# A change to a kernel

A Trainium2 kernel in raw Bass. Each change is traced through the code before it is run; then its result is given, and at the end why.

## The inputs

From the reference program:

~~~python
kernel_name = 'mk_adj_resnorm_d4_adj_r2_55eff1'
~~~

The reference program's inputs, by name, type and shape:

~~~text
x: float32 [128, 128, 256]
adj: float32 [128, 128, 128]
L0_gnn_W1: float32 [512, 256]
L0_gnn_b1: float32 [512]
L0_gnn_gamma: float32 [512]
L0_gnn_beta: float32 [512]
L0_gnn_W2: float32 [256, 512]
L0_gnn_b2: float32 [256]
L1_gnn_W: float32 [256, 512]
L2_gnn_W1: float32 [256, 256]
L2_gnn_b1: float32 [256]
L2_gnn_W2: float32 [256, 256]
L2_gnn_b2: float32 [256]
L2_gnn_W3: float32 [256, 256]
L2_gnn_b3: float32 [256]
L3_gnn_kernel: float32 [256, 256]
~~~

## The kernel

This version passes the check below. Parts that the changes do not touch are left out, as marked.

~~~python
from contextlib import ExitStack
import concourse.bass as bass
from concourse import mybir
F32 = mybir.dt.float32
F32R = mybir.dt.float32r
ALU = mybir.AluOpType
ACT = mybir.ActivationFunctionType
AX_X = mybir.AxisListType.X
LN_EPS = 1e-5
DEG_EPS = 1e-6
TINY = 1.1754944e-38
BANK = dict(R0=1, R1=0, Ax2=0, Tr=0, GP=4, H1=1, Gx=1, XAB=2, AXB=2, TK=2, H2=0, xT=4, P=4,
            H2W=6, H1W=6, G=(5, 7), AP3=7, Ax3=7, W2=2, BW=3)
BANKS = 8
BANK_OF = {
    ('G', 0): (2, 3), ('W2', 0): 0, ('Tr', 0): 1, ('G', 1): (4, 5), ('Gx', 0): 6, ('BW', 0): 7, ('R0', 0): 2,
    ('G', 2): (0, 1), ('Tr', 1): 3, ('R1', 0): 6, ('Gx', 1): 4, ('P', 0): 5, ('R0', 1): 2, ('Tr', 2): 4,
    ('R1', 1): 7, ('Gx', 2): 0, ('G', 3): (1, 2), ('P', 1): 5, ('GP', 0): 7, ('Tr', 3): 2, ('R1', 2): 3,
    ('xT', 0): 0, ('G', 4): (4, 5), ('XAB', 0): 6, ('GP', 1): 0, ('R0', 3): 3, ('AXB', 0): 4, ('P', 2): 6,
    ('Tr', 4): 1, ('xT', 1): 2, ('R1', 3): 3, ('XAB', 1): 4, ('P', 3): 2, ('H1', 0): 6, ('AXB', 1): 4,
    ('Gx', 4): 7, ('H1W', 0): 0, ('GP', 2): 6, ('H2', 0): 4, ('R0', 4): 5, ('R1', 4): 7, ('xT', 2): 1,
    ('G', 5): (2, 3), ('H2W', 0): 4, ('GP', 3): 6, ('H1', 1): 5, ('XAB', 2): 0, ('H1W', 1): 4, ('Tr', 5): 5,
    ('H2', 1): 7, ('P', 4): 0, ('H2W', 1): 4, ('Gx', 5): 2, ('Ax2', 2): 3, ('xT', 3): 5, ('TK', 0): 6,
    ('H1', 2): 2, ('XAB', 3): 3, ('GP', 4): 6, ('H1W', 2): 5, ('AXB', 3): 0, ('H2', 2): 2, ('TK', 1): 3,
    ('R0', 61): 5, ('G', 62): (6, 7), ('H2W', 58): 3, ('AP3', 58): 1, ('Tr', 62): 2, ('Ax2', 59): 5,
    ('xT', 60): 6, ('Gx', 62): 7, ('H1', 59): 3, ('XAB', 60): 4, ('R0', 62): 0, ('R1', 62): 1,
    ('G', 63): (6, 7), ('P', 61): 2, ('AXB', 60): 4, ('Gx', 63): 7, ('H2', 59): 1, ('P', 62): 2,
    ('GP', 61): 6, ('H2W', 59): 4, ('R0', 63): 5, ('Ax3', 58): 1, ('xT', 61): 7, ('R1', 63): 6,
    ('AP3', 59): 4, ('GP', 62): 5, ('H1', 60): 7, ('AXB', 61): 0, ('TK', 58): 6, ('P', 63): 2,
    ('H1W', 60): 4, ('H2', 60): 7, ('Ax2', 61): 6, ('Ax3', 59): 0, ('xT', 62): 1, ('H2W', 60): 4,
    ('H1', 61): 5, ('XAB', 62): 6, ('GP', 63): 2, ('AP3', 60): 3, ('TK', 59): 1, ('H1W', 61): 5,
    ('AXB', 62): 6, ('H2W', 61): 1, ('AXB', 63): 4, ('Ax3', 60): 0, ('Ax2', 62): 6, ('H1', 62): 2,
    ('TK', 60): 3, ('H1W', 62): 1, ('H2', 62): 4, ('Ax3', 61): 5, ('H1', 63): 6, ('H2W', 62): 2,
    ('TK', 61): 7, ('H1W', 63): 3, ('AP3', 62): 1, ('H2W', 63): 4, ('Ax3', 62): 6, ('AP3', 63): 5,
    ('TK', 63): 3,
}
FIRST, LAST = 7, 62
MASKED = 60
def build(nc, x, adjT, w1T, w2T, wab, v1, v2, v3, wk, columns, rows, eye, out):
    NP, C, GP_, D = x.shape
    DH = w1T.shape[2]
    KD, KH = D // C, DH // C
    assert (C, GP_, D, DH) == (128, 2, 256, 512) and NP % 2 == 0 and NP > 8
    with ExitStack() as ctx:
        def sb(name, shape, dt=F32):
            return ctx.enter_context(nc.sbuf_tensor(name, [C, *shape], dt))
        def hi_lo(name, shape):
            return [sb(f"{name}_hi", shape, F32R), sb(f"{name}_lo", shape, F32R)]
        def sem(name):
            return ctx.enter_context(nc.semaphore(name))
        psum = ctx.enter_context(nc.psum_tensor("psum", [C, BANKS, 512], F32))
        w2g = sb("w2g", [KH, D])
        w1T_s, w2c_s = hi_lo("w1T", [KD, DH]), hi_lo("w2c", [KH, D + 2])
        wab_s, wk_s = hi_lo("wab", [KD, 2 * D]), hi_lo("wk", [KD, D])
        v_s = [hi_lo(f"v{j}", [KD, D]) for j in range(3)]
        columns_s, rows_b = sb("columns", [3 * KH + 2 * KD]), sb("rows", [2, D])
        gamma_c, beta_c, b1_c = (columns_s[:, j * KH:(j + 1) * KH] for j in range(3))
        c1_c, c2_c = (columns_s[:, 3 * KH + j * KD:3 * KH + (j + 1) * KD] for j in range(2))
        b2half, c3_b = sb("b2half", [D]), rows_b[:, 1]
        beta_b, w2mean, betaW = sb("beta_b", [KH, C]), sb("w2mean", [D]), sb("betaW", [D])
        ones, ident = sb("ones", [C]), sb("ident", [C])
        eps_c = sb("eps_c", [1])
        RING = 4
        x_in = sb("x_in", [RING, 2, D])
        at_in = sb("at_in", [RING, 2, C])
        HT = sb("HT", [2, C], F32R)
        ht_count, be = sb("ht_count", [2]), sb("be", [2])
        be_inv, be_r, be_rest = sb("be_inv", [2]), sb("be_r", [2], F32R), sb("be_rest", [2])
        BH = sb("BH", [2, 2 * C + 2], F32R)
        dn_max, dn_inv, dinv = sb("dn_max", [2]), sb("dn_inv", [2]), sb("dinv", [2])
        Gl, Gd = sb("Gl", [2, C]), sb("Gd", [2, C])
        dinv_row = nc.dram_tensor("dinv_row", (C, 2), F32, kind="Internal").ap()
        dinv_b = sb("dinv_b", [C, 2])
        GT = [sb(f"GT{b}", [2, C]) for b in range(2)]
        GT_s = [hi_lo(f"GT{b}", [2, C]) for b in range(2)]
# ... lines 76 to 82 stand in the diff
        A = [hi_lo(f"A{b}", [2, C]) for b in range(RING)]
        A_f = [sb(f"A{b}_f", [2, C]) for b in range(RING)]
        degm, rdeg = sb("degm", [2]), sb("rdeg", [2])
        x1 = [sb(f"x1{b}", [2, D]) for b in range(2)]
        x1T = hi_lo("x1T", [KD, 2, C])
        xa, xbw = sb("xa", [2, D]), hi_lo("xbw", [2, D + 2])
        x2, x2c = sb("x2", [2, D]), [sb(f"x2c{b}", [2, D]) for b in range(2)]
        ax2 = hi_lo("ax2", [KD, 2, C])
        h1_f, h1_s, h1w = sb("h1_f", [KD, 2, C]), hi_lo("h1", [KD, 2, C]), sb("h1w", [2, D])
        h2_f, h2_s, h2w = sb("h2_f", [KD, 2, C]), hi_lo("h2", [KD, 2, C]), hi_lo("h2w", [2, D])
        x3 = sb("x3", [2, D])
        nz, nz_count, mask = sb("nz", [2, D]), sb("nz_count", [2]), sb("mask", [2])
        ax3 = hi_lo("ax3", [KD, 2, C])
        tk = sb("tk", [2, D])
        x4 = [sb(f"x4{b}", [2, D]) for b in range(2)]
        w1T_f = r_f[:].rearrange("p (k a) g c -> p k (a g c)", k=KD)
        wab_f = [h1_f[:].rearrange("p m g c -> p (m g c)"), h2_f[:].rearrange("p m g c -> p (m g c)")]
        v_f, wk_f = [x3[:], x4[0][:], x4[1][:]], tk[:]
        class Norm:
            def __init__(self, name, sums=True, lag=0, moments=None):
                if sums:
                    self.s = sb(f"{name}_s", [2, D])
                self.st, self.pad, self.lag = sb(f"{name}_st", [2, 6]), sb(f"{name}_pad", [1]), lag
                self.moments = sb(f"{name}_mv", [2, 2])
                if moments is not None:
                    self.in_psum = psum[:, moments, 0:4].rearrange("p (g t) -> p g t", g=2)
                self.std, self.rstd = sb(f"{name}_std", [2]), sb(f"{name}_rstd", [2])
                self.shift, self.shifted = sb(f"{name}_shift", [2]), sem(f"{name}_shifted")
                self.summed, self.stats = sem(f"{name}_summed"), sem(f"{name}_stats")
                self.varied, self.rooted = sem(f"{name}_varied"), sem(f"{name}_rooted")
                self.inverted, self.done = sem(f"{name}_inverted"), sem(f"{name}_done")
            def mv(self, p):
                return self.in_psum if self.lag and FIRST <= p + self.lag < LAST else self.moments
        n1, n2 = Norm("n1", sums=False), Norm("n2", lag=2, moments=BANK["H1W"])
        n3, n4 = Norm("n3", lag=4, moments=BANK["AP3"]), Norm("n4", lag=5, moments=BANK["H1"])
        w2T_f = [n3.s[:], n4.s[:]]
        eye_loaded, columns_loaded, rows_loaded, w2_loaded = (
            sem(s) for s in ("eye_loaded", "columns_loaded", "rows_loaded", "w2_loaded"))
        wab_loaded = [sem(f"wab_loaded{j}") for j in range(2)]
        v_loaded = [sem(f"v_loaded{j}") for j in range(4)]
        w1_loaded = [sem(f"w1_loaded{j}") for j in range(2)]
        table_loaded = sem("table_loaded")
        consts_step, beta_made, w1_hi, w1_lo, w2_scaled, w2_step = (
            sem(s) for s in ("consts_step", "beta_made", "w1_hi", "w1_lo", "w2_scaled", "w2_step"))
        betaW_made, wab_hi, wab_lo, v_hi, v_lo, b2_made = (
            sem(s) for s in ("betaW_made", "wab_hi", "wab_lo", "v_hi", "v_lo", "b2_made"))
        x_loaded, at_loaded = ([sem(f"{name}_loaded{j}") for j in range(RING)] for name in ("x", "at"))
        stored = [sem(f"stored{j}") for j in range(2)]
        pe_did = {s: sem(f"pe_{s}") for s in BANK}
        ht_made, ht_counted, be_max, be_made, be_hi, be_lo, bh_high, bh_made = (
            sem(s) for s in ("ht_made", "ht_counted", "be_max", "be_made", "be_hi", "be_lo", "bh_high", "bh_made"))
        dn_step, dinv_made, gl_made, gd_made = (sem(s) for s in ("dn_step", "dinv_made", "gl_made", "gd_made"))
        dinv_stored, dinv_spread = sem("dinv_stored"), sem("dinv_spread")
        w_hi, w_lo, gt_made, gx_hi, gx_lo = (sem(s) for s in ("w_hi", "w_lo", "gt_made", "gx_hi", "gx_lo"))
# ... lines 137 to 142 stand in the diff
        gt_hi, gt_lo = sem("gt_hi"), sem("gt_lo")
        a_hi, a_lo, a_copied = sem("a_hi"), sem("a_lo"), sem("a_copied")
        x1T_hi, x1T_lo = sem("x1T_hi"), sem("x1T_lo")
        xa_out, xbw_hi, xbw_lo = sem("xa_out"), sem("xbw_hi"), sem("xbw_lo")
        agg_made = sem("agg_made")
        x2c_made = sem("x2c_made")
        ax2_hi, ax2_lo = sem("ax2_hi"), sem("ax2_lo")
        h1_relu, h1_hi, h1_lo, h1w_out = (sem(s) for s in ("h1_relu", "h1_hi", "h1_lo", "h1w_out"))
        h2_relu, h2_hi, h2_lo, h2w_hi, h2w_lo = (sem(s) for s in ("h2_relu", "h2_hi", "h2_lo", "h2w_hi", "h2w_lo"))
        x3_nz, mask_made = sem("x3_nz"), sem("mask_made")
        tk_masked = sem("tk_masked")
        ax3_hi, ax3_lo, tk_relu = sem("ax3_hi"), sem("ax3_lo"), sem("tk_relu")
        def begun(pair):
            return pair >= 0
        def upto(pair):
            return min(pair, NP - 1) + 1
        def bank(stage, pair):
            return BANK_OF.get((stage, pair), BANK[stage])
        def in_loop(pair, lag):
            return FIRST <= pair + lag < LAST
        def spread(pair):
            return 16 * (pair - FIRST + 1)
        def turned(pair):
            return pair + 1 if pair < FIRST else FIRST + max(0, pair - LAST + 1)
        def inputs(p):
            return 16 * (p // RING + 1)
        def f(ap):
            return ap.bitcast(F32)
        def bc(ap, shape, axis):
            return ap.unsqueeze(axis).to_broadcast(shape)
        def low(e, dst, src, signal):
            return e.tensor_tensor(dst[1][:], src, f(dst[0][:]), ALU.subtract).then_inc(signal, 1)
        def low_r(e, p, h):
            e.wait_ge(r_hi[h], upto(p))
            if begun(p - 1):
                e.wait_ge(pe_did["P"], upto(p - 1))
            half = slice(2 * h, 2 * h + 2)
            e.tensor_tensor(r_s[1][:, half], r_f[:, half], f(r_s[0][:, half]), ALU.subtract).then_inc(r_lo[h], 1)
        def add_squares(e, p):
            e.wait_ge(sq_made, upto(p))
            if begun(p - 1):
                e.wait_ge(sq_sum, upto(p - 1))
            e.tensor_tensor(sq2[:], sq[:, 0:2], sq[:, 2:4], ALU.add).then_inc(sq_half, 1)
        def sum_squares(e, p):
            e.wait_ge(sq_half, upto(p))
            if begun(p - 1):
                e.wait_ge(pe_did["P"], upto(p - 1))
            e.tensor_tensor(sq1[:], sq2[:, 0], sq2[:, 1], ALU.add).then_inc(sq_sum, 1)
        def low_p(e, p):
            e.wait_ge(p_hi, upto(p))
            if begun(p - 1):
                e.wait_ge(pe_did["GP"], upto(p - 1))
            low(e, p_s, p_f[:], p_lo)
        def make_xb(e, p):
            e.wait_ge(b2_made, 1)
            e.wait_ge(x_loaded[p % RING], inputs(p))
            if begun(p - 1):
                e.wait_ge(n1.summed, upto(p - 1))
            e.tensor_tensor(xb[:], x_in[:, p % RING], bc(b2half[:], [C, 2, D], 1), ALU.add).then_inc(xb_made, 1)
# ... lines 202 to 212 left out
        def sum_n4(e, p):
            if p >= MASKED:
                e.wait_ge(tk_relu, upto(p))
                e.wait_ge(n4.done, upto(p - 1))
                e.tensor_tensor(n4.s[:], tk[:], x3[:], ALU.add).then_inc(n4.summed, 1)
            else:
                e.wait_ge(tk_masked, upto(p))
                e.tensor_tensor(n4.s[:], n4.s[:], x3[:], ALU.add).then_inc(n4.summed, 1)
        def low_w1(e, h):
            half = slice(h * 2 * C, (h + 1) * 2 * C)
# ... lines 223 to 240 left out
        def _(sp):
# ... lines 242 to 245 left out
            def input_free(p):
                sp.wait_ge(pe_did["Gx"], upto(p))
                sp.wait_ge(xb_made, upto(p))
                sp.wait_ge(pe_did["G"], upto(p))
# ... lines 250 to 259 left out
            def spread_dinv(p):
                sp.wait_ge(dinv_made, upto(p))
                if in_loop(p - 1, 0):
# ... lines 263 to 265 left out
                if in_loop(p - 1, 0):
                    sp.wait_ge(gt_made, upto(p - 1))
# ... lines 268 to 270 left out
            def load_w1(h):
                half = slice(h * 2 * C, (h + 1) * 2 * C)
# ... lines 273 to 278 left out
            def fill():
# ... lines 280 to 284 left out
                sp.dma_start(ident[:], eye).then_inc(eye_loaded, 16)
# ... lines 286 to 307 left out
            def body(n):
                if n + 2 < NP:
                    reload(n + 2)
                if n < LAST:
# ... lines 312 to 319 left out
        def _(pe):
            ALL = slice(None)
# ... lines 322 to 329 left out
                for t, ab in enumerate(terms):
                    a, b = ab
                    last = mm(o, a[state], b[1 - state], False, stop and t == len(terms) - 1)
                return last
            def part(s, *idx):
                return [s[0][idx], s[1][idx]]
            def cols(m):
                return slice(m * C, (m + 1) * C)
            def propagate_T(stage, p, state, adj):
                for m in range(KD):
                    for g in range(2):
                        last = mm(psum[:, bank(stage, p), (2 * m + g) * C:(2 * m + g + 1) * C],
                                  state[:, g, cols(m)], adj[:, g, :], True, True)
                last.then_inc(pe_did[stage], 1)
            def by_state(stage, p, stateT, w):
                return [(psum[:, bank(stage, p), g * D:(g + 1) * D],
                         [(part(stateT, ALL, m, g), part(w, ALL, m)) for m in range(KD)]) for g in range(2)]
            def G(p):
                pe.wait_ge(bh_made, upto(p))
                pe.wait_ge(w_lo, upto(p))
                for g in range(2):
                    last = mm(psum[:, bank("G", p)[g], 0:2 * C + 2], HT[:, g, :], BH[:, g, :], True, True)
                last.then_inc(pe_did["G"], 1)
            def Tr(p):
                if p == 0:
                    pe.wait_ge(eye_loaded, 16)
                pe.wait_ge(gd_made, upto(p))
                for g in range(2):
                    last = pe.transpose(psum[:, bank("Tr", p), cols(g)], Gd[:, g, :], ident[:])
                last.then_inc(pe_did["Tr"], 1)
            def Gx(p):
                pe.wait_ge(gt_made, upto(p))
                pe.wait_ge(x_loaded[p % RING], inputs(p))
                propagate_T("Gx", p, x_in[:, p % RING], GT[p % 2])
            def R(p, h):
                if p == 0:
                    pe.wait_ge(w1_lo, h + 1)
                outs = [(psum[:, bank(f"R{h}", p), (m % 2) * 2 * C:(m % 2 + 1) * 2 * C],
                         [(part(w1T_s, ALL, kk, cols(m)), part(gx, ALL, kk)) for kk in range(KD)])
                        for m in (2 * h, 2 * h + 1)]
                pe.wait_ge(gx_hi, upto(p))
                for j, (o, terms) in enumerate(outs):
                    early(o, terms, 0)
                    if j == 0:
                        pe.wait_ge(gx_lo, upto(p))
                    last = late(o, terms, 0)
                last.then_inc(pe_did[f"R{h}"], 1)
            def P(p, h):
                if p == 0 and h == 0:
                    pe.wait_ge(w2_step, 4)
                outs = [(psum[:, bank("P", p) + g, 0:D + 2],
                         [(part(r_s, ALL, m, g), part(w2c_s, ALL, m)) for m in (2 * h, 2 * h + 1)]) for g in range(2)]
                pe.wait_ge(r_hi[h], upto(p))
                for o, terms in outs:
                    early(o, terms, 1, start=h == 0)
                pe.wait_ge(r_lo[h], upto(p))
                for o, terms in outs:
# ... lines 387 to 392 stand in the diff
            def GP(p):
                outs = [(psum[:, bank("GP", p), g * D:(g + 1) * D],
                         [(part(GT_s[p % 2], ALL, g), part(p_s, ALL, g))]) for g in range(2)]
                pe.wait_ge(p_hi, upto(p))
                pe.wait_ge(gt_lo, upto(p))
                for j, (o, terms) in enumerate(outs):
                    early(o, terms, 0)
                    if j == 0:
                        pe.wait_ge(p_lo, upto(p))
                    last = late(o, terms, 0)
                last.then_inc(pe_did["GP"], 1)
            def xT(p):
                pe.wait_ge(n1.done, upto(p))
                for m in range(KD):
                    for g in range(2):
                        last = pe.transpose(psum[:, bank("xT", p), (2 * m + g) * C:(2 * m + g + 1) * C],
                                            x1[p % 2][:, g, cols(m)], ident[:])
                last.then_inc(pe_did["xT"], 1)
            def XAB(p):
                if p == 0:
                    pe.wait_ge(wab_lo, 2)
                outs = [(psum[:, bank("XAB", p) + g, :],
                         [(part(x1T, ALL, m, g), part(wab_s, ALL, m)) for m in range(KD)]) for g in range(2)]
                pe.wait_ge(x1T_hi, upto(p))
                for o, terms in outs:
                    early(o, terms, 1)
                pe.wait_ge(x1T_lo, upto(p))
                for o, terms in outs:
                    last = late(o, terms, 1)
                last.then_inc(pe_did["XAB"], 1)
            def AXB(p):
                outs = [(psum[:, bank("AXB", p) + g, 0:D + 2],
                         [(part(A[p % RING], ALL, g), part(xbw, ALL, g))]) for g in range(2)]
                pe.wait_ge(xbw_hi, upto(p))
                pe.wait_ge(a_hi, upto(p))
                pe.wait_ge(a_lo, upto(p))
                if bank("AXB", p) == bank("XAB", p):
                    pe.wait_ge(xbw_lo, upto(p))
                for o, terms in outs:
                    early(o, terms, 0)
                pe.wait_ge(xbw_lo, upto(p))
                for o, terms in outs:
                    last = late(o, terms, 0)
                last.then_inc(pe_did["AXB"], 1)
            def Ax2(p):
                pe.wait_ge(n2.done, upto(p))
                pe.wait_ge(a_copied, upto(p))
                propagate_T("Ax2", p, x2, A_f[p % RING])
            def H1(p):
                if p == 0:
                    pe.wait_ge(v_lo, 1)
                outs = [(psum[:, bank("H1", p), m * 2 * C:(m + 1) * 2 * C],
                         [(part(v_s[0], ALL, kk, cols(m)), part(ax2, ALL, kk)) for kk in range(KD)])
                        for m in range(KD)]
                pe.wait_ge(ax2_hi, upto(p))
                for j, (o, terms) in enumerate(outs):
                    early(o, terms, 0)
# ... lines 450 to 516 left out
            def fill():
                pe.wait_ge(consts_step, 1)
                keep_busy(BANKS - 1, 10)
                G(0)
                w2_columns()
                Tr(0)
                G(1)
                Gx(0)
                betaW_rows()
                pe.wait_ge(gd_made, 1)
# ... lines 527 to 529 left out
                G(2)
                Tr(1)
                pe.wait_ge(gx_lo, 1)
                R(0, 1)
                pe.wait_ge(gd_made, 2)
                Gx(1)
                pe.wait_ge(r_relu[1], 1)
                P(0, 0)
                pe.wait_ge(r_relu[0], 1)
                R(1, 0)
                P(0, 1)
                squares(0)
                pe.wait_ge(gx_lo, 2)
                Tr(2)
                pe.wait_ge(betaW_made, 1)
                R(1, 1)
                pe.wait_ge(gd_made, 3)
                Gx(2)
                pe.wait_ge(r_relu[0], 2)
                G(3)
                pe.wait_ge(p_made, 1)
                P(1, 0)
                pe.wait_ge(r_relu[1], 2)
                GP(0)
                pe.wait_ge(gd_made, 4)
                R(2, 0)
                P(1, 1)
                Tr(3)
# ... lines 558 to 566 left out
                G(4)
# ... lines 568 to 573 left out
                pe.wait_ge(gd_made, 5)
                AXB(0)
                pe.wait_ge(xbw_lo, 1)
                P(2, 0)
                P(2, 1)
                pe.wait_ge(gx_lo, 4)
                Tr(4)
# ... lines 581 to 591 left out
                P(3, 0)
# ... lines 593 to 596 left out
                P(3, 1)
# ... lines 598 to 612 left out
                G(5)
# ... lines 614 to 626 left out
                pe.wait_ge(gd_made, 6)
                AXB(2)
                pe.wait_ge(h1_relu, 2)
                Tr(5)
# ... lines 631 to 633 left out
                P(4, 0)
                P(4, 1)
# ... lines 636 to 671 left out
                G(6)
# ... lines 673 to 682 left out
                pe.wait_ge(gd_made, 7)
                AP3(2)
                pe.wait_ge(x1T_lo, 5)
                P(5, 0)
                P(5, 1)
                squares(5)
                pe.wait_ge(ax2_lo, 4)
                Tr(6)
# ... lines 691 to 703 left out
            def body(n):
# ... lines 705 to 710 left out
                G(n)
# ... lines 712 to 721 left out
                pe.wait_ge(gd_made, n + 1)
                AP3(n - 4)
                pe.wait_ge(x1T_lo, n - 1)
                pe.wait_ge(gd_made, n + 1)
                P(n - 1, 0)
                P(n - 1, 1)
# ... lines 728 to 741 left out
            def drain():
# ... lines 743 to 747 left out
                G(62)
# ... lines 749 to 755 left out
                Tr(62)
                pe.wait_ge(r_relu[0], 62)
                Ax2(59)
                pe.wait_ge(gd_made, 63)
# ... lines 760 to 772 left out
                G(63)
                pe.wait_ge(gt_hi, 63)
                pe.wait_ge(h1_relu, 60)
                P(61, 0)
                P(61, 1)
                squares(61)
                pe.wait_ge(r_relu[0], 63)
                Tr(63)
                pe.wait_ge(gd_made, 64)
# ... lines 782 to 787 left out
                P(62, 0)
                pe.wait_ge(h1w_out, 60)
                GP(61)
                P(62, 1)
# ... lines 792 to 817 left out
                P(63, 0)
                pe.wait_ge(n3.summed, 60)
                H1W(60)
                P(63, 1)
# ... lines 822 to 898 left out
            for n in range(FIRST, LAST):
# ... lines 900 to 902 left out
        def _(act):
# ... lines 904 to 940 left out
            def round_r(p, h):
                act.wait_ge(r_relu[h], upto(p))
                if begun(p - 1):
                    act.wait_ge(pe_did["P"], upto(p - 1))
# ... lines 945 to 957 left out
            def copy_GT(p):
                act.wait_ge(pe_did["Tr"], turned(p))
                if in_loop(p - 1, 0):
                    act.wait_ge(gt_made, upto(p - 1))
# ... lines 962 to 965 left out
                copy(GT[p % 2][:].rearrange("p a b -> p (a b)"),
                     psum[:, bank("Tr", p), 0:2 * C]).then_inc(gt_made, 1)
            def round_GT(p):
                if begun(p - 2):
                    act.wait_ge(pe_did["GP"], upto(p - 2))
                if in_loop(p, 0):
                    act.wait_ge(gt_made, upto(p))
                    copy(GT_s[p % 2][0][:], GT[p % 2][:]).then_inc(gt_hi, 1)
                    return
                copy(GT_s[p % 2][0][:].rearrange("p a b -> p (a b)"),
                     psum[:, bank("Tr", p), 0:2 * C]).then_inc(gt_hi, 1)
# ... lines 977 to 991 left out
            def square_mean(p):
                b = bank("P", p)
                act.wait_ge(pe_did["P"], upto(p))
                act.activation(h_mean2[:], psum[:, b:b + 2, D], ACT.Square, scale=1.0 / DH).then_inc(hm2, 1)
# ... lines 996 to 1064 left out
            def round_weights(p):
                act.wait_ge(at_loaded[p % RING], inputs(p))
                if begun(p - 1):
                    act.wait_ge(pe_did["G"], upto(p - 1))
# ... lines 1069 to 1074 left out
            def round_w1(h):
                half = slice(h * 2 * C, (h + 1) * 2 * C)
# ... lines 1077 to 1435 left out
            for n in range(FIRST, LAST):
# ... lines 1437 to 1439 left out
        def _(dve):
# ... lines 1441 to 1453 left out
                dve.memset(nm.pad[:], 0.0)
                if begun(p - 1):
                    dve.wait_ge(nm.rooted, upto(p - 1))
                for g in range(2):
                    last = dve.bn_aggr(nm.mv(p)[:, g, :], nm.st[:, g, :])
                last.then_inc(nm.varied, 1)
            def moments(nm, p):
                stats(nm, p)
                mean_var(nm, p)
            def invert(nm, p):
                dve.wait_ge(nm.rooted, upto(p))
                if begun(p - 1):
                    dve.wait_ge(nm.done, upto(p - 1))
                dve.reciprocal(nm.rstd[:], nm.std[:]).then_inc(nm.inverted, 1)
            def shift(nm, p):
                dve.wait_ge(nm.inverted, upto(p))
                dve.scalar_tensor_tensor(out=nm.shift[:], in0=nm.mv(p)[:, :, 0], scalar=-1.0, in1=nm.rstd[:],
                                         op0=ALU.mult, op1=ALU.mult).then_inc(nm.shifted, 1)
            def invert_shift(nm, p):
                invert(nm, p)
                shift(nm, p)
            def make_x1(p):
                invert(n1, p)
                if begun(p - 2):
                    dve.wait_ge(pe_did["xT"], upto(p - 2))
                    dve.wait_ge(n2.summed, upto(p - 2))
                dve.wait_ge(n1.inverted, upto(p))
                for g in range(2):
                    last = dve.tensor_scalar(x1[p % 2][:, g, :], sum_in_psum(p, g), n1.mv(p)[:, g, 0:1],
                                             n1.rstd[:, g:g + 1], ALU.subtract, ALU.mult)
                last.then_inc(n1.done, 1)
            def low_psum(stage, dst, high_made, signal, p):
                dve.wait_ge(high_made, upto(p))
                low(dve, dst, flat(bank(stage, p)), signal)
            def low_x1T(p):
                low_psum("xT", x1T, x1T_hi, x1T_lo, p)
            def low_h2w(p):
                low_psum("H2W", h2w, h2w_hi, h2w_lo, p)
            def low_ax2(p):
                low_psum("Ax2", ax2, ax2_hi, ax2_lo, p)
            def low_ax3(p):
                low_psum("Ax3", ax3, ax3_hi, ax3_lo, p)
            def low_gx(p):
                low_psum("Gx", gx, gx_hi, gx_lo, p)
            def low_xbw(p):
                dve.wait_ge(xbw_hi, upto(p))
                dve.wait_ge(xa_out, upto(p))
                b = bank("XAB", p)
                dve.tensor_tensor(xbw[1][:, :, 0:D], psum[:, b:b + 2, D:2 * D],
                                  f(xbw[0][:, :, 0:D]), ALU.subtract).then_inc(xbw_lo, 1)
            def count_nonzero(p):
                dve.wait_ge(n3.done, upto(p))
                if begun(p - 1):
                    dve.wait_ge(n4.summed, upto(p - 1))
                for g in range(2):
                    last = dve.tensor_scalar(nz[:, g, :], x3[:, g, :], 0.0, 0.0, ALU.not_equal, ALU.add,
                                             accum_out=nz_count[:, g:g + 1])
# ... lines 1511 to 1522 stand in the diff
                dve.reciprocal(dn_inv[:], dn_max[:]).then_inc(dn_step, 1)
                dve.wait_ge(dn_step, 3 * p + 3)
                if p > FIRST and in_loop(p - 1, 0):
# ... lines 1526 to 1539 stand in the diff
                if in_loop(p - 1, 0):
                    dve.wait_ge(gt_made, upto(p - 1))
                dve.tensor_tensor(Gl[:], psum[:, both, C:2 * C], bc(dinv[:], [C, 2, C], 2),
                                  ALU.mult).then_inc(gl_made, 1)
                dve.wait_ge(gl_made, turned(p))
                for g in range(2):
                    last = dve.scalar_tensor_tensor(out=Gd[:, g, :], in0=psum[:, b[g], 0:C],
                                                    scalar=dinv[:, g:g + 1], in1=Gl[:, g, :],
                                                    op0=ALU.mult, op1=ALU.add)
                last.then_inc(gd_made, 1)
            def count_edges(p):
                dve.wait_ge(at_loaded[p % RING], inputs(p))
                if begun(p - 1):
                    dve.wait_ge(pe_did["G"], upto(p - 1))
                dve.tensor_scalar(HT[:], at_in[:, p % RING], 0.0, None, ALU.not_equal).then_inc(ht_made, 1)
                dve.wait_ge(ht_made, upto(p))
                dve.tensor_reduce(ht_count[:], f(HT[:]), AX_X, ALU.add).then_inc(ht_counted, 1)
            def invert_edges(p):
                dve.wait_ge(ht_counted, upto(p))
                dve.tensor_scalar(be[:], ht_count[:], 1.0, None, ALU.max).then_inc(be_max, 1)
                dve.wait_ge(be_max, upto(p))
# ... lines 1561 to 1571 stand in the diff
                                         in1=eps_c[:].to_broadcast([C, 2]),
                                         op0=ALU.add, op1=ALU.max).then_inc(hve, 1)
            def make_p(p):
                b = bank("P", p)
                dve.wait_ge(hstd, upto(p))
                dve.reciprocal(h_rstd[:], h_std[:]).then_inc(hrstd, 1)
                if p == 0:
                    dve.wait_ge(betaW_made, 1)
                dve.wait_ge(hrstd, upto(p))
                if begun(p - 1):
                    dve.wait_ge(p_hi, upto(p - 1))
                    dve.wait_ge(p_lo, upto(p - 1))
                for g in range(2):
                    last = dve.scalar_tensor_tensor(out=p_f[:, g, :], in0=psum[:, b + g, 0:D],
                                                    scalar=h_rstd[:, g:g + 1], in1=betaW[:],
                                                    op0=ALU.mult, op1=ALU.add)
                last.then_inc(p_made, 1)
            def node_degree(p):
                b = bank("AXB", p)
                dve.wait_ge(pe_did["AXB"], upto(p))
                dve.tensor_scalar(degm[:], psum[:, b:b + 2, D], DEG_EPS, None, ALU.max).then_inc(deg_step, 1)
                dve.wait_ge(deg_step, 2 * p + 1)
                dve.reciprocal(rdeg[:], degm[:]).then_inc(deg_step, 1)
            def make_agg(p):
                b = bank("AXB", p)
                dve.wait_ge(xa_out, upto(p))
                dve.wait_ge(deg_step, 2 * p + 2)
                for g in range(2):
                    o = psum[:, b + g, 0:D]
                    last = dve.scalar_tensor_tensor(out=o, in0=o, scalar=rdeg[:, g:g + 1], in1=xa[:, g, :],
                                                    op0=ALU.mult, op1=ALU.add)
                last.then_inc(agg_made, 1)
            def sum_n2(p):
                b = bank("AXB", p)
                dve.wait_ge(agg_made, upto(p))
                if begun(p - 1):
                    dve.wait_ge(n2.done, upto(p - 1))
                dve.scalar_tensor_tensor(out=n2.s[:], in0=psum[:, b:b + 2, 0:D], scalar=0.0, in1=x1[p % 2][:],
                                         op0=ALU.max, op1=ALU.add).then_inc(n2.summed, 1)
            def sum_n1(p):
                dve.wait_ge(pe_did["GP"], upto(p))
                dve.wait_ge(xb_made, upto(p))
                dve.scalar_tensor_tensor(out=flat(bank("GP", p)),
                                         in0=xb[:].rearrange("p g d -> p (g d)"), scalar=2.0,
                                         in1=flat(bank("GP", p)), op0=ALU.mult,
                                         op1=ALU.add).then_inc(n1.summed, 1)
            def sum_n3(p):
                dve.wait_ge(pe_did["AP3"], upto(p))
                dve.wait_ge(x2c_made, upto(p))
                if begun(p - 1):
                    dve.wait_ge(n3.done, upto(p - 1))
                dve.tensor_tensor(n3.s[:].rearrange("p g d -> p (g d)"), flat(bank("AP3", p)),
                                  x2c[p % 2][:].rearrange("p g d -> p (g d)"), ALU.add).then_inc(n3.summed, 1)
            def scale_w2():
                dve.wait_ge(columns_loaded, 16)
                dve.wait_ge(w2_loaded, 16 * 2)
                for m in range(KH):
                    dve.tensor_scalar(w2g[:, m, :], w2T_f[m // 2][:, m % 2], gamma_c[:, m:m + 1], None,
                                      ALU.mult).then_inc(w2_scaled, 1)
            def mean_w2():
                dve.wait_ge(pe_did["W2"], 1)
                dve.tensor_scalar(w2mean[:], psum[:, bank("W2", 0), 0:D], 1.0 / DH, None, ALU.mult).then_inc(w2_step, 1)
# ... lines 1634 to 1655 left out
            def fill():
# ... lines 1657 to 1673 left out
                scale_G(0)
# ... lines 1675 to 1680 left out
                scale_G(1)
# ... lines 1682 to 1690 left out
                scale_G(2)
# ... lines 1692 to 1696 left out
                scale_G(3)
# ... lines 1698 to 1707 left out
                scale_G(4)
# ... lines 1709 to 1759 left out
                scale_G(5)
# ... lines 1761 to 1781 left out
                low_ax2(2)
                low_x1T(3)
                make_p(4)
                sum_n3(1)
                stats(n3, 1)
                mean_var(n3, 1)
                low_p(dve, 4)
                stats(n4, 0)
                invert(n3, 1)
                mean_var(n4, 0)
                shift(n3, 1)
                sum_n1(4)
                low_xbw(3)
                invert(n4, 0)
                shift(n4, 0)
                stats(n1, 4)
                node_degree(3)
                mean_var(n1, 4)
                make_agg(3)
                low_ax3(1)
                sum_n2(3)
                stats(n2, 3)
                mean_var(n2, 3)
                invert(n2, 3)
                shift(n2, 3)
                make_x1(4)
                count_nonzero(1)
                low_x1T(4)
                low_h2w(2)
                low_ax2(3)
                scale_G(6)
                count_edges(7)
                invert_edges(7)
                low_xbw(4)
                sum_n3(2)
                stats(n3, 2)
                mean_var(n3, 2)
                stats(n4, 1)
                invert(n3, 2)
                mean_var(n4, 1)
                shift(n3, 2)
                invert(n4, 1)
                shift(n4, 1)
                wide_var(5)
                make_p(5)
                node_degree(4)
                make_agg(4)
                sum_n2(4)
                low_ax3(2)
                stats(n2, 4)
                low_gx(6)
                mean_var(n2, 4)
                sum_n1(5)
                stats(n1, 5)
                mean_var(n1, 5)
                invert(n2, 4)
                shift(n2, 4)
# ... lines 1839 to 1848 stand in the diff
                low_xbw(n - 2)
                sum_n3(n - 4)
                moments(n3, n - 4)
                stats(n4, n - 5)
                invert(n3, n - 4)
                dve.wait_ge(h1_relu, n - 2)
                mean_var(n4, n - 5)
                shift(n3, n - 4)
                invert_shift(n4, n - 5)
                wide_var(n - 1)
                make_p(n - 1)
                node_degree(n - 2)
                make_agg(n - 2)
                sum_n2(n - 2)
                low_ax3(n - 4)
                stats(n2, n - 2)
                low_gx(n)
                dve.wait_ge(h1w_out, n - 2)
                mean_var(n2, n - 2)
                sum_n1(n - 1)
                moments(n1, n - 1)
                invert_shift(n2, n - 2)
            def drain():
                scale_G(62)
                low_h2w(58)
                make_x1(60)
                count_nonzero(57)
                low_ax2(59)
                count_edges(63)
                sum_n3(58)
                invert_edges(63)
                low_x1T(60)
                stats(n3, 58)
                low_gx(62)
                make_xb(dve, 61)
                add_squares(dve, 61)
                mean_var(n3, 58)
                scale_G(63)
                stats(n4, 57)
                low_xbw(60)
                invert(n3, 58)
                wide_var(61)
                make_p(61)
                shift(n3, 58)
                node_degree(60)
                low_p(dve, 61)
                make_agg(60)
                sum_n2(60)
                stats(n2, 60)
                mean_var(n2, 60)
                sum_n1(61)
                low_h2(dve, 59)
                stats(n1, 61)
                mean_var(n4, 57)
                mean_var(n1, 61)
                low_gx(63)
                invert(n2, 60)
# ... lines 1906 to 2034 left out
            for n in range(FIRST, LAST):
# ... lines 2036 to 2038 left out
        def _(pool):
# ... lines 2040 to 2045 left out
            def spread_high(p):
                pool.wait_ge(be_hi, upto(p))
                if begun(p - 1):
                    pool.wait_ge(pe_did["G"], upto(p - 1))
# ... lines 2050 to 2055 left out
            def scale_GT(p):
                pool.wait_ge(gd_made, upto(p))
                pool.wait_ge(dinv_spread, spread(p))
                pool.wait_ge(gt_made, upto(p - 1))
# ... lines 2060 to 2062 left out
                pool.tensor_tensor(GT[p % 2][:], Gd[:], dinv_b[:].rearrange("p c g -> p g c"), ALU.mult).then_inc(gt_made, 1)
            def low_GT(p):
                pool.wait_ge(gt_made, upto(p))
# ... lines 2066 to 2069 left out
            def make_x2c(p):
# ... lines 2071 to 2074 left out
                pool.tensor_tensor(x2c[p % 2][:], x2[:], bc(c3_b, [C, 2, D], 1), ALU.add).then_inc(x2c_made, 1)
# ... lines 2076 to 2214 left out
            for n in range(FIRST, LAST):
# ... lines 2216 to 2223 left out
    N, C, D = x.shape
# ... lines 2225 to 2250 left out
~~~

## The check

Each version is built for the chip and then run in the instruction-level simulator with its race detector on. The run must end, and the outputs must be finite and agree with the reference within bounds. A version can fail by a data race, a semaphore race, a deadlock, NaN or inf, wrong values, a read of memory that it has not written, or a refusal by the build. The simulator fills memory that was never written with NaN and refuses most reads of bytes that still belong to an earlier tile.

## Change 1, to the kernel above

~~~diff
--- before.py
+++ after.py
@@ -76,7 +76,7 @@
         gx = hi_lo("gx", [KD, 2, C])
         r_f, r_s = sb("r_f", [KH, 2, C]), hi_lo("r", [KH, 2, C])
         sq, sq2, sq1 = sb("sq", [KH, 2, C]), sb("sq2", [2, 2, C]), sb("sq1", [2, C])
-        h_mean2 = sb("h_mean2", [2])
+        h_mean2, h_sq = sb("h_mean2", [2]), sb("h_sq", [2])
         h_veps, h_std, h_rstd = sb("h_veps", [2]), sb("h_std", [2]), sb("h_rstd", [2])
         p_f, p_s = sb("p_f", [2, D]), hi_lo("p", [2, D])
         xb = sb("xb", [2, D])
@@ -137,6 +137,7 @@
         r_relu, r_hi = [sem(f"r_relu{j}") for j in range(2)], [sem(f"r_hi{j}") for j in range(2)]
         r_lo = [sem(f"r_lo{j}") for j in range(2)]
         sq_made, sq_half, sq_sum = sem("sq_made"), sem("sq_half"), sem("sq_sum")
+        sq_added = sem("sq_added")
         hm2, hv, hve, hstd, hrstd = (sem(s) for s in ("h_mean2", "h_var", "h_veps", "h_std", "h_rstd"))
         deg_step = sem("deg_step")
         p_made, p_hi, p_lo, xb_made = sem("p_made"), sem("p_hi"), sem("p_lo"), sem("xb_made")
@@ -387,6 +388,13 @@
                     late(o, terms, 1, stop=h == 1)
             def squares(p):
                 pe.wait_ge(sq_sum, upto(p))
+                if p + 1 < LAST:
+                    if p == 0:
+                        pe.wait_ge(eye_loaded, 16)
+                    for g in range(2):
+                        last = pe.transpose(psum[:, bank("P", p) + g, 3 * C:4 * C], sq1[:, g, :], ident[:])
+                    last.then_inc(pe_did["P"], 1)
+                    return
                 for g in range(2):
                     last = mm(psum[:, bank("P", p) + g, D + 2:D + 3], sq1[:, g, :], ones[:, 0:1], True, True)
                 last.then_inc(pe_did["P"], 1)
@@ -1511,12 +1519,17 @@
                 last.then_inc(x3_nz, 1)
                 dve.wait_ge(x3_nz, upto(p))
                 dve.tensor_scalar(mask[:], nz_count[:], 0.0, None, ALU.is_gt).then_inc(mask_made, 1)
-            def scale_G(p):
+            def invert_degrees(p):
                 b = bank("G", p)
                 both = slice(b[0], b[1] + 1, b[1] - b[0])
                 dn = psum[:, b[1], 2 * C + 2:2 * C + 4]
                 dve.wait_ge(pe_did["G"], upto(p))
-                dve.tensor_reduce(dn, psum[:, both, 2 * C:2 * C + 2], AX_X, ALU.add).then_inc(dn_step, 1)
+                if in_loop(p, 0):
+                    for g in range(2):
+                        last = dve.tensor_reduce(dn[:, g:g + 1], psum[:, b[g], 2 * C:2 * C + 2], AX_X, ALU.add)
+                else:
+                    last = dve.tensor_reduce(dn, psum[:, both, 2 * C:2 * C + 2], AX_X, ALU.add)
+                last.then_inc(dn_step, 1)
                 dve.wait_ge(dn_step, 3 * p + 1)
                 dve.tensor_scalar(dn_max[:], dn, TINY, None, ALU.max).then_inc(dn_step, 1)
                 dve.wait_ge(dn_step, 3 * p + 2)
@@ -1526,14 +1539,18 @@
                     dve.wait_ge(dinv_stored, spread(p - 1))
                 dve.scalar_tensor_tensor(out=dinv[:], in0=dn, scalar=0.0, in1=dn_inv[:],
                                          op0=ALU.is_gt, op1=ALU.mult).then_inc(dinv_made, 1)
-                if in_loop(p, 0):
-                    if in_loop(p - 1, 0):
-                        dve.wait_ge(gt_made, upto(p - 1))
-                    else:
-                        dve.wait_ge(pe_did["Tr"], turned(p - 1))
-                    dve.tensor_reduce(Gd[:], psum[:, both, 0:2 * C].rearrange("p g (h c) -> p g c h", h=2),
-                                      AX_X, ALU.add).then_inc(gd_made, 1)
-                    return
+            def add_halves(p):
+                b = bank("G", p)
+                if in_loop(p - 1, 0):
+                    dve.wait_ge(gt_made, upto(p - 1))
+                else:
+                    dve.wait_ge(pe_did["Tr"], turned(p - 1))
+                dve.tensor_reduce(Gd[:], psum[:, b[0]:b[1] + 1:2, 0:2 * C].rearrange("p g (h c) -> p g c h", h=2),
+                                  AX_X, ALU.add).then_inc(gd_made, 1)
+            def scale_G(p):
+                b = bank("G", p)
+                both = slice(b[0], b[1] + 1, b[1] - b[0])
+                invert_degrees(p)
                 dve.wait_ge(dinv_made, upto(p))
                 if begun(p - 1):
                     dve.wait_ge(pe_did["Tr"], turned(p - 1))
@@ -1561,11 +1578,22 @@
                 if begun(p - 1):
                     dve.wait_ge(bh_made, upto(p - 1))
                 dve.reciprocal(be_inv[:], be[:]).then_inc(be_made, 1)
+            def add_columns(p):
+                b = bank("P", p)
+                dve.wait_ge(pe_did["P"], upto(p))
+                dve.wait_ge(hm2, upto(p))
+                if begun(p - 1):
+                    dve.wait_ge(hv, upto(p - 1))
+                dve.tensor_reduce(h_sq[:], psum[:, b:b + 2, 3 * C:4 * C], AX_X, ALU.add).then_inc(sq_added, 1)
             def wide_var(p):
                 b = bank("P", p)
+                if p + 1 < LAST:
+                    add_columns(p)
+                    dve.wait_ge(sq_added, upto(p))
                 h_var = psum[:, b:b + 2, D + 4]
                 dve.wait_ge(hm2, upto(p))
-                dve.scalar_tensor_tensor(out=h_var, in0=psum[:, b:b + 2, D + 2], scalar=1.0 / DH,
+                dve.scalar_tensor_tensor(out=h_var, in0=h_sq[:] if p + 1 < LAST else psum[:, b:b + 2, D + 2],
+                                         scalar=1.0 / DH,
                                          in1=h_mean2[:], op0=ALU.mult, op1=ALU.subtract).then_inc(hv, 1)
                 dve.wait_ge(hv, upto(p))
                 dve.scalar_tensor_tensor(out=h_veps[:], in0=h_var, scalar=LN_EPS,
@@ -1839,10 +1867,11 @@
             def body(n):
                 make_x1(n - 2)
                 count_nonzero(n - 5)
+                invert_degrees(n)
                 low_x1T(n - 2)
                 low_h2w(n - 4)
                 low_ax2(n - 3)
-                scale_G(n)
+                add_halves(n)
                 if n + 1 < NP:
                     count_edges(n + 1)
                     invert_edges(n + 1)
~~~

### Trace

1. Hunks in order.
- Hunk 1 adds SBUF `h_sq` [128, 2] fp32.
- Hunk 2 adds semaphore `sq_added`.
- Hunk 3: `squares(p)` for p ≤ 60 transposes `sq1[:, g, :]` into bank `bank("P", p) + g`, columns 384:512, and increments `pe_did["P"]`. Pairs 61 to 63 keep the matmul into column 258.
- Hunk 4: the first part of `scale_G` becomes `invert_degrees`; in-loop pairs reduce `dn` with two instructions, one per bank.
- Hunk 5: the in-loop `Gd` reduce moves to `add_halves`, with banks `b[0]:b[1] + 1:2`; `scale_G` calls `invert_degrees`.
- Hunk 6: `add_columns` reduces columns 384:512 into `h_sq`; `wide_var` reads `h_sq` for p ≤ 60.
- Hunk 7: `body(n)` runs `invert_degrees(n)` before `low_x1T(n - 2)` and `add_halves(n)` at the old place.

2. Values and legality of the transpose. The old matmul used `sq1[:, g, :]` as the stationary operand with a ones column, giving out[c] = sum over k of sq1[k, g, c]. The transpose gives out[c, k] = sq1[k, g, c], and the free-axis add gives the same sum. The operands are fp32 SBUF [128, 128], the output is fp32 PSUM, 512 bytes inside one bank. `tensor_reduce` has one PSUM input. The new `scalar_tensor_tensor` has two SBUF inputs, both at partition 0.

3. Does the transpose disturb the P accumulation? The Trainium skill, "PSUM — Partial Sum Buffer", states that a first matmul clears written-bits over the bank, not data. In every printed order `squares(p)` follows `P(p, 1)`, so the group in columns 0:258 has been issued in full, and matmuls complete in program order. Columns 384:512 are disjoint from 0:258 and from `h_var` at column 260.

4. Do columns 384:512 hold something live? Loop P banks are 4 and 5. The other residents: `GP` and `xT` on bank 4, G on (5, 7) in columns 0:260, `n2.in_psum` on bank 6, n3 on bank 7, n4 on bank 1. `xT(p)` fills all of bank 4 and is read by `low_x1T`. P(n-1) waits `x1T_lo >= n - 1` and `gd_made >= n + 1` before writing, and `squares` comes after it on PE. `GP(n-1)` overwrites bank 4 only after `p_hi`, which `make_p` feeds through `p_made`; `make_p` follows `wide_var` on DVE. Lines 728 to 741, with the loop's place of `squares`, are left out.

5. Bank exclusion for `add_columns`. It waits `pe_did["P"] >= upto(p)` (transposes done) and `hm2 >= upto(p)` (ACT's `square_mean` read of the same banks done). The next PE user of those banks waits on `p_made` or its successors, for example `pe.wait_ge(p_made, 1)` before `P(1, 0)`. `make_p` waits `hstd`, downstream of `hve`, `hv` and `sq_added`. The read is ordered on both sides.

6. `h_sq` and `sq_added`. Write: `add_columns(p)`. Read: `wide_var(p)` after `sq_added >= upto(p)`. The next write waits `hv >= upto(p - 1)`. Increments occur for p = 0 to 60 in order: p = 0 waits 1, p = 30 waits 31, p = 60 (body(61)) waits 61. `wide_var(61)` in drain has 62 < 62 false and reads column 258, written by `squares(61)` under the same condition. `pe_did["P"]` still gains one per pair. `ident` is covered by `eye_loaded >= 16`, already waited in `Tr(0)`.

7. Bank slice of `add_halves`. It is called only for n = 7 to 61. `BANK_OF` has G entries for 0 to 5, 62 and 63, so these pairs use (5, 7): `5:8:2` equals the old `slice(5, 8, 2)`.

8. Split `dn` reduce. g = 0 reads bank 5 columns 256:258 and writes bank 7 column 258; g = 1 reads bank 7 columns 256:258 and writes column 259. The bytes are disjoint. Only the last increments `dn_step`, so the count stays three per pair: n = 7 waits 22, 23, 24; n = 61 waits 184 to 186. The signal on the last instruction stands for both because the DVE queue is strict FIFO, as the PSUM page says of it.

9. Waits that move. `add_halves` keeps the `gt_made` and `pe_did["Tr"]` waits for the `Gd` overwrite. Its read of G's banks is covered by `dve.wait_ge(pe_did["G"], upto(p))` in `invert_degrees(n)`, earlier on the same queue. `gd_made` counts are unchanged.

10. Deadlock question. DVE now blocks on `pe_did["G"] >= n + 1` before `low_x1T(n - 2)`, `low_h2w(n - 4)` and `low_ax2(n - 3)`. A cycle forms if PE waits before G(n) on `x1T_lo >= n - 1`, `h2w_lo >= n - 3` or `ax2_lo >= n - 2`. Printed: `x1T_lo >= n - 1` stands after G(n), before P(n-1); the fill analogue `ax2_lo, 4` stands after `squares(5)`, also after G(6). `AP3(n - 4)`, by its name the consumer of `h2w`, follows G(n) too. G's own waits, `bh_made` and `w_lo`, come from `invert_edges(n)` in the previous body. Lines 705 to 710, directly before G(n), are left out. The wait on `dinv_stored >= spread(p - 1)` depends on `dinv_made` of the previous body and SP's order, partly left out. The printed lines form no cycle.

11. Bank question for the earlier position. `invert_degrees(n)` reads banks 5 and 7 and writes bank 7 columns 258:260. Bank 7 is shared with `AP3`, `Ax3` and n3's moments. `AP3(n - 4)` waits `gd_made >= n + 1`, incremented by `add_halves(n)`, which follows `invert_degrees(n)` on DVE; the last `dn` access is the instruction that increments `dinv_made`, complete earlier in FIFO order. Earlier users of bank 7, such as `Ax3` readers, must be done before G(n) writes it, and `invert_degrees` waits for G(n). Previously the `dn` read was followed at once by the `Gd` reduce with no wait on `dinv_made`, so the chain of order is the same with three instructions between.

12. `dinv` is written earlier. Its reader in the loop is SP's `spread_dinv`, guarded by `dinv_stored` for p > 7. For p = 7 the reader is `scale_G(6)`, whose completion `gd_made` was reached long before; `make_x1(5)` and the intervening waits lie between. `dn_max` and `dn_inv` are chained by `dn_step`.

13. Weighing. No printed line yields a race, a miscount or an illegal operand. The riskiest new access is the PSUM read in `add_columns`, closed by `dve.wait_ge(pe_did["P"], upto(p))` and `dve.wait_ge(hm2, upto(p))`. The remaining exposure is the hoisted wait on G(n), where the PE lines before G(n) are left out; the printed waits all fall after G(n). The forecast is that this version passes.

Verdict before the run: it passes the check (chance of passing: 80 in 100).

### Result

The version passed the check. It also gave the right result on a Trainium2 chip.

## Why change 1 passed

A near version failed with a data race:

~~~text
PsumBankConflict: PSUM bank conflict (core 0): Activation READ(psum) and the earlier DVE READ(psum) both use PSUM bank 5, partitions 0-31, and nothing orders them: the earlier instruction is DVE instruction #67 and engine Activation is only synchronized with DVE instructions through #58.
Prior Instruction I-21259 : DVE TensorReduce wait:S[pe_P]>=1 out=[dt.float32@h_sq_set:[[2, 128], [1, 2]]] in=[dt.float32@psum_set+2944:[[4096, 128], [512, 2], [1, 128]]] op=AluOpType.add axis=AxisListType.X  update:S[sq_added]++1
[cut]
~~~

From that version to this one (the hunks that bear on the fault; 3 others are left out):

~~~diff
--- before.py
+++ after.py
@@ -1573,4 +1582,5 @@
                 b = bank("P", p)
                 dve.wait_ge(pe_did["P"], upto(p))
+                dve.wait_ge(hm2, upto(p))
                 if begun(p - 1):
                     dve.wait_ge(hv, upto(p - 1))
~~~

The exposed place is the PSUM read in `add_columns`. It and ACT's `square_mean` are both released by `pe_did["P"] >= upto(p)`, and both read `psum[:, b:b + 2, ...]`. The columns differ, 384:512 against column 256, but the banks are the same.

The Trainium skill, "PSUM — Partial Sum Buffer", gives the rule. Two engines on one bank and quadrant at once collide, even read against read and on disjoint columns. The message applies the same rule.

`dve.wait_ge(hm2, upto(p))` in `add_columns` holds the reduce until `square_mean` has incremented `hm2`. The kernel before the change had this wait in `wide_var`, ahead of its first PSUM read. The new reduce runs ahead of that wait and needs its own.

The near version lacks the line. Its message names I-21259, the reduce into `h_sq`, with `pe_P>=1` as its printed wait. The offset 2944 is 5 × 512 + 384, which is bank 5 from `('P', 0): 5` at column `3 * C`. The Activation instruction is cut from the message and is likely `square_mean(0)`. The near version on a chip: not run.

The trace in hindsight. Step 5 decided it by naming the `hm2` wait, and step 13 ranked that read as the riskiest.

Some steps rested on left-out lines or a guess:
- Step 4 checked only the loop banks, without the loop's place of `squares`.
- Step 5 took the next PE user from one fill example.
- Step 10 relied on unseen lines before `G(n)`, the unseen sources of `bh_made` and `w_lo` (the printed `invert_edges` signals only `be_max` and `be_made`), and `AP3` "by its name".
- Step 12 relied on SP's unseen read of `dinv`.
- Steps 8 and 11 read queue FIFO as completion order, which goes beyond the cited page.

The pass settles the deadlock doubt over the hoisted `G(n)` wait, and the race detector reported nothing at these places.

To carry over. When a change adds a VectorE read of PSUM ahead of an existing wait, list the ScalarE accesses to the same banks that the same PE semaphore releases, and check that a wait orders the two. Reads on disjoint columns of one bank and quadrant need that order too.
